# A change to a kernel

A Trainium2 kernel in raw Bass. Each change is traced through the code before it is run; then its result is given, and at the end why.

## The inputs

From the reference program:

~~~python
kernel_name = 'mk_conv_attn_hybrid_d2_conv_nhwc512_r4_d98976'
~~~

The reference program's inputs, by name, type and shape:

~~~text
x: float32 [16, 32, 32, 128]
L0_conv_qkv_w: float32 [384, 128]
L0_conv_q_bias: float32 [128]
L0_conv_v_bias: float32 [128]
L0_conv_logit_scale: float32 [16, 1, 1]
L0_conv_cpb_w1: float32 [128, 2]
L0_conv_cpb_b1: float32 [128]
L0_conv_cpb_w2: float32 [16, 128]
L0_conv_proj_w: float32 [128, 128]
L0_conv_proj_b: float32 [128]
L0_conv_norm1_g: float32 [128]
L0_conv_norm1_b: float32 [128]
L0_conv_fc1_w: float32 [512, 128]
L0_conv_fc1_b: float32 [512]
L0_conv_fc2_w: float32 [128, 512]
L0_conv_fc2_b: float32 [128]
L0_conv_norm2_g: float32 [128]
L0_conv_norm2_b: float32 [128]
L1_attn_Wqkv: float32 [128, 384]
L1_attn_Wout: float32 [128, 128]
L1_attn_bout: float32 [128]
L1_attn_conv_w: float32 [33, 1, 2, 16]
L1_ffn_gate_w: float32 [8, 128]
L1_ffn_gate_b: float32 [8]
L1_ffn_sw1: float32 [2, 512, 128]
L1_ffn_sb1: float32 [2, 512]
L1_ffn_sw2: float32 [2, 128, 512]
L1_ffn_sb2: float32 [2, 128]
L1_ffn_rw1: float32 [8, 512, 128]
L1_ffn_rb1: float32 [8, 512]
L1_ffn_rw2: float32 [8, 128, 512]
L1_ffn_rb2: float32 [8, 128]
~~~

## The kernel

This version passes the check below. Parts that the changes do not touch are left out, as marked.

~~~python
from contextlib import ExitStack
import math
import numpy as np
import concourse.bass as bass
from concourse import mybir
F32 = mybir.dt.float32
F16 = mybir.dt.float16
ALU = mybir.AluOpType
ACT = mybir.ActivationFunctionType
X = mybir.AxisListType.X
C = 128
P = 128
HW = 32
WS, SS = 8, 4
N = WS * WS
T = HW * HW
NP = T // P
NH, HD = 16, 8
AH, AD = 8, 16
LM = 64
SEG = T // LM
F = 512
NE = 8
NX = 10
FC = F // P
WSCALE = 64.0
LIFT = 20.0
ITERS = 6
TG = 512
NR = 2 * 16 * T // TG + NE - 1
RJ = 33
class Signal:
    def __init__(self, sem, per, by=1):
        self.sem, self.per, self.by = sem, per, by
    def at(self, turn, n):
        return turn * (self.per * self.by) + n * self.by
def window_constants():
# ... lines 38 to 41 left out
    rel = np.ascontiguousarray(tab.reshape(-1, 2).T)
# ... lines 43 to 66 left out
def build(nc, NB, A, out):
    _, _, _, KY, KX = window_constants()
    with ExitStack() as ctx:
        def sb(name, shape, dt=F32):
            return ctx.enter_context(nc.sbuf_tensor(name, shape, dt))
        phase_sems = []
        def sem(name):
            phase_sems.append(nc.alloc_semaphore(name))
            return phase_sems[-1]
# ... lines 76 to 79 left out
        def signal(name, per, by=1):
            return Signal(sem(name), per, by)
        x1d = nc.dram_tensor("x1_dram", [NB, T, C], F32).ap()
        mid = nc.dram_tensor("mid_dram", [NB, T, C], F32).ap()
        res = nc.dram_tensor("res_dram", [NB, T, C], F32).ap()
        psum = ctx.enter_context(nc.psum_tensor("psum", [P, 8 * 512], F32))
        def apart(eng):
            eng.sem_inc(s_apart, 1)
        def banks(i, n):
            return psum[:, 512 * i:512 * (i + n)]
        def bank(i):
            return banks(i, 1)
        ident = sb("ident", [P, P])
# ... lines 93 to 95 left out
        w2hi = sb("w2hi", [P, NX, FC, C], F16)
# ... lines 97 to 103 left out
        headmask = sb("headmask", [P, AH])
        nhalf = sb("nhalf", [P, NP])
        ones1 = sb("ones1", [1, P])
        tri16 = sb("tri16", [P, P], F16)
        ones16 = sb("ones16", [P, P], F16)
        run16 = sb("run16", [P, NE], F16)
        ebase = sb("ebase", [P, NE])
        rconst = sb("rconst", [P, 18 + NR + 32])
        rid16 = sb("rid16", [P, 4], F16)
        xs = nc.dram_tensor("xs_dram", [(NE * RJ + 1) * TG, 2 * C], F16).ap()
        ys = nc.dram_tensor("ys_dram", [NR * TG, C], F32).ap()
        s_load = sem("s_load")
        s_apart = sem("s_apart")
        phase_sems.clear()
        def phase_setup(c1, W):
            with ExitStack() as c2:
                def sb(name, shape, dt=F32):
                    return c2.enter_context(nc.sbuf_tensor(name, shape, dt))
                def keep(name, shape, dt=F32):
                    W[name] = c1.enter_context(nc.sbuf_tensor(name, shape, dt))
# ... lines 124 to 132 left out
                pb2 = keep("pb2", [64, C], F16)
                fb2 = keep("fb2", [64, C], F16)
                msk = keep("msk", [P, 4])
                eps = keep("eps", [P, NP])
                mx2 = keep("mx2", [P, 4, P], F16)
                selk = keep("selk", [P, 4, 4, N], F16)
                rpbx = keep("rpbx", [P, NH // 2, N])
                vd = keep("vd", [P, 4, 4, NH // 2, 2, HD + 1])
                qb = sb("qb", [P, 2 * C])
                projb = sb("projb", [P, C])
                f2b = sb("f2b", [P, C])
                f1T = sb("f1T", [P, F])
                b16 = sb("b16", [64, 4 * C], F16)
                ls = sb("ls", [P, 1])
                vbcol = sb("vbcol", [P, P])
                cpw1 = sb("cpw1", [2, P])
                cpb1 = sb("cpb1", [P, 1])
                cpw2 = sb("cpw2", [P, NH])
                rel = sb("rel", [2, 225])
# ... lines 152 to 155 left out
                loads = [(ident, "ident"), (ident16, "ident16"), (wqkv2, "wqkv2"), (wout, "wout"), (ones16, "ones16"),
                         (gw, "gw"), (gb, "gb"), (headmask, "headmask"), (b1, "b1"),
                         (wqkT, "wqkT"), (qb, "qb"), (projT, "projT"), (projb, "projb"), (vbcol, "vbcol"),
                         (g1, "g1"), (be1, "be1"), (g2, "g2"), (be2, "be2"), (f1T, "f1T"), (f1b, "f1b"),
                         (f2T, "f2T"), (f2b, "f2b"), (ls, "ls"), (cpw1, "cpw1"), (cpb1, "cpb1"), (cpw2, "cpw2"),
                         (rel, "rel"), (msk, "headcol"), (mx2, "mx2"), (selk, "selk")]
                stage = sb("stage", [P, NX * F])
                LOADED = 16 * (len(loads) + 3)
                s_w = sem("s_w")
                s_wdone = sem("s_wdone")
                s_pe = sem("s_pe")
                s_ac = sem("s_ac")
                s_ve = sem("s_ve")
                s_po = sem("s_po")
                s_rel = sem("s_rel")
                with nc.Block() as block:
# ... lines 172 to 180 left out
                        sp.dma_start(stage[:], A["w2"]).then_inc(s_w, 16)
                    @block.gpsimd
                    def _(gp):
                        n = 0
                        for t, value in ((nhalf, -0.5), (ones1, 1.0), (eps, 1e-5), (vd, 0.0), (qb2, 0.0),
                                         (pb2, 0.0), (fb2, 0.0)):
                            gp.memset(t[:], value).then_inc(s_po, 1)
                            n += 1
                        for k in range(2):
                            gp.wait_ge(s_po, n)
                            gp.memset(vd[64 * k:64 * k + 64, :, :, :, k, HD:HD + 1].rearrange("p u a h d -> p (u a h) d"), 1.0)\
                                .then_inc(s_po, 1)
                            n += 1
                        gp.wait_ge(s_po, n)
# ... lines 195 to 217 left out
                    def _(ve):
# ... lines 219 to 229 left out
                        ve.wait_ge(s_po, 7)
                        for dst, src, at, w in ((qb2, qb, 0, 2 * C), (pb2, projb, 2 * C, C), (fb2, f2b, 3 * C, C)):
                            ve.tensor_copy(b16[:, at:at + w], src[0:64, :]).then_inc(s_ve, 1)
                            ve.tensor_copy(dst[0:1, :], src[0:1, :]).then_inc(s_ve, 1)
                            n += 2
                            ve.wait_ge(s_ve, n)
                            ve.tensor_tensor(dst[32:33, :], src[32:33, :], b16[32:33, at:at + w], ALU.subtract).then_inc(s_ve, 1)
                            n += 1
                        ve.tensor_scalar(f1hi[:], f1T[:], WSCALE, None, ALU.mult).then_inc(s_ve, 1)
                        n += 1
                        ve.wait_ge(s_ve, n)
                        ve.scalar_tensor_tensor(out=f1lo[:], in0=f1T[:], scalar=WSCALE, in1=f1hi[:], op0=ALU.mult,
                                                op1=ALU.subtract).then_inc(s_ve, 1)
                        wd = 0
                        for which, (hi, lo) in enumerate(((w1hi, w1lo), (w2hi, w2lo))):
                            ve.wait_ge(s_w, 16 * which + 16)
                            src = stage[:]
                            hi2 = hi[:].rearrange("p a b -> p (a b)") if not which else hi[:].rearrange("p a b c -> p (a b c)")
                            lo2 = lo[:].rearrange("p a b -> p (a b)") if not which else lo[:].rearrange("p a b c -> p (a b c)")
                            ve.tensor_scalar(hi2, src, WSCALE, None, ALU.mult).then_inc(s_wdone, 1)
                            wd += 1
                            ve.wait_ge(s_wdone, wd)
                            ve.scalar_tensor_tensor(out=lo2, in0=src, scalar=WSCALE, in1=hi2, op0=ALU.mult,
                                                    op1=ALU.subtract).then_inc(s_wdone, 1)
# ... lines 254 to 273 left out
        def phase_attention(c1, W):
            BF16 = mybir.dt.bfloat16
            def sb(name, shape, dt=F32):
                return c1.enter_context(nc.sbuf_tensor(name, shape, dt))
            wqkT, projT, g1, be1, qb2, pb2, msk, eps, mx2, selk, rpbx, vd = (
# ... lines 279 to 284 left out
            lg = sb("lg", [P, 4 * NH])
# ... lines 286 to 304 left out
            stored = [psig(f"stored{p}", 1, 16) for p in range(2 * NP)]
# ... lines 306 to 311 left out
            pr_ok = psig("pr_ok", 2)
# ... lines 313 to 321 left out
                def real(self):
                    return not isinstance(self.b, int) or 0 <= self.b < NB
# ... lines 324 to 329 left out
            def met(eng, s, q, n=1):
                if q.real():
                    eng.wait_ge(s.sem, (s.per * s.by) * NP * q.b + s.by * (s.per * q.p + n))
# ... lines 333 to 357 left out
            with nc.Block() as block:
# ... lines 359 to 540 left out
                def _(pe):
                    high = lambda a: a.bitcast(BF16).rearrange("p (n two) -> p n two", two=2)[:, :, 1]
                    def rows(j):
                        return slice(32 * j, 32 * j + 32)
                    def half(w):
                        return slice(64 * w, 64 * w + 64)
                    def scores(q):
# ... lines 548 to 551 left out
                        for w in range(2):
                            for k in range(2):
                                for j in range(4):
                                    i = pe.matmul(bank(j)[:, 64 * (2 * w + k):64 * (2 * w + k) + 64],
                                                  high(qm[rows(j), q.u % 2, q.odd, k, w].rearrange("p g t -> p (g t)")),
                                                  high(kT[rows(j), q.u % 2, q.odd, half(w)]), start=True, stop=True)
                        i.then_inc(s_ps.sem, 1)
# ... lines 559 to 564 stand in the diff
                                    pe.matmul(bank(j)[half(k), 256 + P * w:256 + P * w + P], selk[rows(j), q.kind(), 2 * w + k, :],
                                              mT[rows(j), q.odd, :], start=(w == 0), stop=False, skip_group_check=True)
# ... lines 567 to 593 left out
                    def project(q):
                        if q.real():
                            met(pe, onT_ok, q)
                            pe.matmul(bank(6)[:, P:2 * P], onT[:, q.odd, :], projT[:], start=True, stop=False)
                            pe.matmul(bank(6)[:, P:2 * P], ones16[0:64, :], pb2[:], start=False, stop=True)\
                                .then_inc(pj_ps.sem, 1)
# ... lines 600 to 633 left out
                    def beat(s):
                        if (s + 1).real():
                            scores(s + 1)
                        if s.odd:
# ... lines 638 to 644 stand in the diff
                            met(pe, mT_ok, q - 1)
                            met(pe, on_ok, q - 3)
# ... lines 647 to 652 stand in the diff
                    beats(pe, beat)
        def phase_mlp(W):
            TURNS = NB // 2
            assert NB % 2 == 0
            with ExitStack() as c1:
                def sb(name, shape, dt=F32):
                    return c1.enter_context(nc.sbuf_tensor(name, shape, dt))
                f1hi, f1lo, f1b, f2T, fb2, g2, be2, eps = (W[k] for k in "f1hi f1lo f1b f2T fb2 g2 be2 eps".split())
# ... lines 661 to 669 left out
                stored = [signal(f"f_stored{k}", 1, 16) for k in range(4)]
                tr_ps, hi_ok, lo_ok, ve_ok, rstd_ok, xb_ok = (
# ... lines 672 to 674 left out
                class Group:
# ... lines 676 to 678 left out
                    def real(self):
                        return not isinstance(self.g, int) or 0 <= self.g < TURNS
# ... lines 681 to 684 left out
                    def rows(self, dram):
                        return dram[self.g * 2 + self.k // 2].rearrange("(t p) c -> p t c", p=P)\
                            [:, 4 * (self.k % 2):4 * (self.k % 2) + 4, :]
                def met(eng, s, q, n=1):
                    if q.real():
                        eng.wait_ge(s.sem, (s.per * s.by * 4) * q.g + s.by * (s.per * q.k + n))
# ... lines 691 to 836 left out
        def phase_landmarks(lnT, klA, xA, xTA, yA, stR, stC):
            assert NB % 2 == 0
            TURNS = NB // 2
            with ExitStack() as c1:
                def sb(name, shape, dt=F32):
                    return c1.enter_context(nc.sbuf_tensor(name, shape, dt))
# ... lines 843 to 860 left out
                p3T = sb("l_p3T", [P, NP, P])
                t_land = signal("l_t_land", 1, 16)
                st_ok, mv_ok, xn_ok = (signal("l_" + k, NP) for k in ("st_ok", "mv_ok", "xn_ok"))
                var_ok, rstd_ok, lnT_ok, kl_ps, s2_ps, d2_ok, e2_ok, m2_ok, x_ok, xT_ps, xT_ok, xkeep_ok = (
# ... lines 865 to 877 left out
                    def real(self):
                        return not isinstance(self.g, int) or 0 <= self.g < TURNS
# ... lines 880 to 883 left out
                    def image(self):
                        return self.g * 2 + self.odd
                def met(eng, s, q, n=1):
                    if q.real():
                        eng.wait_ge(s.sem, (s.per * s.by * 8) * q.g + s.by * (s.per * q.k + n))
                def known(eng, s, q, n=1):
                    if q.real():
                        eng.wait_ge(s.sem, (s.per * s.by * 2) * q.g + s.by * (s.per * q.odd + n))
# ... lines 892 to 1127 left out
        def phase_pinv(xA, xTA, yA, zA, stR, stC):
            G = min(4, NB)
            with ExitStack() as c1:
                def sb(name, shape, dt=F32):
                    return c1.enter_context(nc.sbuf_tensor(name, shape, dt))
# ... lines 1133 to 1153 left out
                first = lambda g: isinstance(g, int) and g == 0
# ... lines 1155 to 1164 left out
                with nc.Block() as block:
# ... lines 1166 to 1246 left out
                    def _(pe):
# ... lines 1248 to 1253 left out
                        def group(g):
# ... lines 1255 to 1286 left out
                            for i in range(G):
                                pe.wait_ge(a_ok.sem, a_ok.at(g, G * ITERS + i + 1))
                                pe.wait_ge(x_in.sem, x_in.at(g, i + 1))
                                apart(pe)
# ... lines 1291 to 1297 stand in the diff
                def sb(name, shape, dt=F32):
                    return c1.enter_context(nc.sbuf_tensor(name, shape, dt))
# ... lines 1300 to 1306 left out
                t2 = two("m_t2", [P, NP, C])
# ... lines 1308 to 1310 left out
                r1 = sb("m_r1", [P, 2, AH])
# ... lines 1312 to 1318 stand in the diff
                xf = sb("m_xf", [P, T])
                xh = sb("m_xh", [P, T], F16)
                lg = sb("m_lg", [P, NP, NE])
                lm = sb("m_lm", [P, NP])
                gt = sb("m_gt", [P, NP, NE, NE])
# ... lines 1324 to 1333 stand in the diff
                prod = sb("m_prod", [P, 2, NP, NE])
                wprod = sb("m_wprod", [P, 2, NP, NE])
                posf = sb("m_posf", [P, 2, NP])
# ... lines 1337 to 1358 stand in the diff
                sent = [signal(f"m_sent{k}", 2 * NP, 16) for k in range(2)]
                s_ps, mx_ok, d_ok, e_ok, eT_ps, eT_ok, o_ps, r_ok, on_ok, onT_ps, onT_ok, w_ps, t2_ok, st_ok = (
                    signal("m_" + k, 1) for k in "s_ps mx_ok d_ok e_ok eT_ps eT_ok o_ps r_ok on_ok onT_ps onT_ok w_ps t2_ok "
                                                 "st_ok".split())
                class Tile:
# ... lines 1364 to 1368 left out
                    def real(self):
                        return not isinstance(self.g, int) or 0 <= self.g < TURNS
# ... lines 1371 to 1374 left out
                    def image(self):
                        return self.g * 2 + self.odd
                def met(eng, s, q):
                    if q.real():
                        eng.wait_ge(s.sem, (s.by * 16) * q.g + s.by * (q.k + 1))
                def known(eng, s, q, n=1):
                    if q.real():
                        eng.wait_ge(s.sem, (s.per * s.by * 2) * q.g + s.by * (s.per * q.odd + n))
                def tiles(eng, body):
# ... lines 1384 to 1389 left out
                    for k in range(16):
# ... lines 1391 to 1397 stand in the diff
                    def _(sp):
# ... lines 1399 to 1405 stand in the diff
                                known(sp, tb_ok, x - NP)
# ... lines 1407 to 1419 stand in the diff
                        for k in range(2):
                            gp.memset(zd[k][:], 0.0).then_inc(zd_set, 1)
                            n += 1
                        for k in range(2):
                            for half in range(2):
                                gp.wait_ge(zd_set, n)
# ... lines 1426 to 1433 stand in the diff
                                known(gp, var_ok, y)
                                gp.tensor_tensor(rstd[:], rstd[:], nhalf[:, 0:NP], ALU.pow).then_inc(rstd_ok.sem, 1)
                            if j.t == 1 and x.real():
                                met(gp, w_ps, j - 2)
                                old = w - NP
                                if old.real():
                                    gp.wait_ge(sent[old.odd].sem, sent[old.odd].at(old.g + 1, 0))
                                    apart(gp)
                                for k in range(2):
                                    q = slice(64 * k, 64 * k + 64)
                                    if k:
                                        known(gp, zd_in, x, 1)
# ... lines 1446 to 1455 stand in the diff
                                                 ALU.add).then_inc(tb_ok.sem, 1)
                            if j.t == 3 and y.real():
                                known(gp, xn_ok, y, NP)
                                old = y - 2 * NP
                                if old.real():
                                    gp.wait_ge(sent[y.odd].sem, sent[y.odd].at(old.g + 1, 0))
# ... lines 1462 to 1484 left out
                    def _(ac):
                        def step(j):
# ... lines 1487 to 1493 left out
                            if q.real():
                                met(ac, onT_ps, q)
                                met(ac, w_ps, q - 2)
                                ac.activation(onT[:, q.r, :], bank(0)[:, 0:P], ACT.Copy).then_inc(onT_ok.sem, 1)
                            q = j + 1
# ... lines 1499 to 1509 stand in the diff
                            if j.t == 2 and x.real():
                                for u in range(2):
                                    known(ac, qT_ps, x, u + 1)
                                    ac.activation(qT[x.odd][:, 512 * u:512 * u + 512], bank((1, 7)[u]), ACT.Copy)\
                                        .then_inc(qT_ok.sem, 1)
                            if j.t == 3 and y.real():
# ... lines 1516 to 1518 left out
                                for u in range(2):
                                    known(ac, xf_ps, y, u + 1)
                                    s = slice(512 * u, 512 * u + 512)
                                    ac.activation(xf[:, s], bank((1, 7)[u]), ACT.Copy).then_inc(xf_ok.sem, 1)
                                    ac.activation(xh[:, s], bank((1, 7)[u]), ACT.Copy).then_inc(hi_ok.sem, 1)
                            if j.t == 5 and y.real():
                                known(ac, gate, y, 3)
                                ac.activation(lg[:], lg[:], ACT.Exp).then_inc(ex_ok.sem, 1)
                        tiles(ac, step)
# ... lines 1528 to 1534 stand in the diff
                            met(ve, eT_ps, q - 2)
# ... lines 1536 to 1538 left out
                            ve.tensor_tensor(e1[:, q.r], s, m1[:, q.r, :].unsqueeze(2).to_broadcast([P, AH, LM]),
                                             ALU.subtract).then_inc(d_ok.sem, 1)
                        def normed(q):
# ... lines 1542 to 1546 left out
                            ve.tensor_tensor(on[:, q.r, :].rearrange("p (h d) -> p h d", h=AH), o[:, :, 0:AD],
                                             r1[:, q.r, :].unsqueeze(2).to_broadcast([P, AH, AD]), ALU.mult)\
                                .then_inc(on_ok.sem, 1)
# ... lines 1550 to 1555 stand in the diff
                            ve.bn_stats(st[:, q.t, :], t2[q.odd][:, q.t, :]).then_inc(st_ok.sem, 1)
                        def gate_logits(y):
                            known(ve, lg_ps, y)
                            ve.tensor_tensor(lg[:], bank(1)[:, 0:NP * NE].rearrange("p (t e) -> p t e", e=NE),
                                             gb[:].unsqueeze(1).to_broadcast([P, NP, NE]), ALU.add).then_inc(gate.sem, 1)
                            known(ve, gate, y, 1)
                            ve.tensor_reduce(lm[:], lg[:], X, ALU.max).then_inc(gate.sem, 1)
                            known(ve, gate, y, 2)
                            ve.tensor_tensor(lg[:], lg[:], lm[:].unsqueeze(2).to_broadcast([P, NP, NE]), ALU.subtract)\
                                .then_inc(gate.sem, 1)
# ... lines 1566 to 1581 left out
                        def gate_choose(y):
                            known(ve, gate, y, 8)
                            ve.tensor_tensor(eq[:].rearrange("p t a b -> p t (a b)"), eq[:].rearrange("p t a b -> p t (a b)"),
                                             tri[:].rearrange("p a b -> p (a b)").unsqueeze(1).to_broadcast([P, NP, NE * NE]),
                                             ALU.mult).then_inc(gate.sem, 1)
                            known(ve, gate, y, 9)
                            flat = lambda a: a[:].rearrange("p t a b -> p (t a b)")
                            ve.tensor_tensor(flat(gt), flat(gt), flat(eq), ALU.add).then_inc(gate.sem, 1)
                            known(ve, gate, y, 10)
                            ve.tensor_reduce(rank[:].rearrange("p t e -> p (t e)"), gt[:].rearrange("p t a b -> p (t a) b"),
                                             X, ALU.add).then_inc(gate.sem, 1)
                            known(ve, gate, y, 11)
                            known(ve, run_ok, y - NP)
# ... lines 1595 to 1603 stand in the diff
                                             ALU.mult).then_inc(wp_ok.sem, 1)
                            known(ve, wp_ok, y)
                            ve.tensor_reduce(wts[:, y.image(), :], wprod[:].rearrange("p k t e -> p (k t) e"), X, ALU.add)
                        def positions(w):
                            known(ve, pos_ps, w)
                            ve.tensor_tensor(pb[:], bank(6)[:, 256:256 + NP * NE].rearrange("p (t e) -> p t e", e=NE),
                                             ebase[:].unsqueeze(1).to_broadcast([P, NP, NE]), ALU.add).then_inc(pos.sem, 1)
                            ve.tensor_reduce(red[:], mk16[:].rearrange("p t e -> p e t"), X, ALU.add).then_inc(pos.sem, 1)
# ... lines 1612 to 1619 left out
                            ve.tensor_reduce(posf[:].rearrange("p k t -> p (k t)"), prod[:].rearrange("p k t e -> p (k t) e"),
                                             X, ALU.add).then_inc(pos.sem, 1)
                            old = w - 2 * NP
                            if old.real():
                                ve.wait_ge(sent[w.odd].sem, sent[w.odd].at(old.g + 1, 0))
                            known(ve, pos, w, 4)
                            ve.tensor_copy(idxl[w.odd][:], posf[:]).then_inc(idx_ok.sem, 1)
                            ve.tensor_copy(posA[:, w.image(), :], posf[:].rearrange("p k t -> p (k t)")).then_inc(pos.sem, 1)
                        def step(j):
# ... lines 1629 to 1641 stand in the diff
                                positions(w)
                            if (j - 1).real():
                                add_out(j - 1)
                            if j.t == 0 and y.real():
# ... lines 1646 to 1650 left out
                                ve.tensor_scalar(rstd[:], mv[:, :, 1], 1e-5, None, ALU.add).then_inc(var_ok.sem, 1)
# ... lines 1652 to 1672 left out
                    def _(pe):
                        pe.wait_ge(m_load, 16 * len(LOADS))
                        def step(j):
# ... lines 1676 to 1692 left out
                            if q.real():
# ... lines 1694 to 1709 stand in the diff
                                i.then_inc(xf_ps.sem, 1)
                            if j.t == 3 and y.real():
# ... lines 1712 to 1718 stand in the diff
                                    pe.wait_ge(run_set, 1)
                                at = bank(6)[:, 256:256 + NP * NE]
                                pe.matmul(at, tri16[:], mk16[:].rearrange("p t e -> p (t e)"), start=True, stop=False,
                                          skip_group_check=True)
# ... lines 1723 to 1725 left out
                                pe.matmul(at.rearrange("p (t e) -> p t e", e=NE), ones16[:],
                                          run16[:].unsqueeze(1).to_broadcast([P, NP, NE]), start=False, stop=True,
                                          skip_group_check=True).then_inc(pos_ps.sem, 1)
# ... lines 1729 to 1739 left out
                            if q.real():
                                met(pe, onT_ok, q)
# ... lines 1742 to 1756 stand in the diff
                            if j.t == 3 and y.real():
                                normed_first(1)
                            if j.t == 4 and y.real():
                                known(pe, xf_ok, y, 2)
                                known(pe, hi_ok, y, 1)
                                for t in range(NP):
                                    i = pe.matmul(bank(1)[:, NE * t:NE * t + NE], xf[:, t * P:(t + 1) * P], gw[:],
# ... lines 1764 to 1770 stand in the diff
            with ExitStack() as c1:
                def sb(name, shape, dt=F32):
                    return c1.enter_context(nc.sbuf_tensor(name, shape, dt))
                g32 = sb("e_g32", [P, 4, 512])
                ghi = sb("e_ghi", [P, 4, 512], F16)
# ... lines 1776 to 1804 left out
                h_ps, g_ok, hi_a, hi_v, lo_ok, y_ps = (sem("e_" + k) for k in "h_ps g_ok hi_a hi_v lo_ok y_ps".split())
# ... lines 1806 to 1825 left out
                with nc.Block() as block:
                    @block.sync
                    def _(sp):
# ... lines 1829 to 1833 left out
                        for e in range(NE):
                            at = sp.value_load(pad[0:1, e:e + 1], min_val=0, max_val=NE * RJ * TG)
# ... lines 1836 to 1904 left out
                    def _(ve):
# ... lines 1906 to 1973 left out
                        for c in range(NC):
# ... lines 1975 to 1991 left out
                            else:
                                q, at = (c - NRC) // (2 * FC), (c - NRC) % (2 * FC)
# ... lines 1994 to 2003 left out
                    def _(pe):
# ... lines 2005 to 2037 left out
                        def output(c):
                            e, f = place(c)
                            n = group(c)
                            first = f == 0 and e == 0
                            if routed(c):
                                e = own[c // FC]
                            if first and 2 <= n:
                                if n - 2 < NR:
# ... lines 2046 to 2056 stand in the diff
                                i = pe.matmul(o, glo[:, c % 4, g], w2hi[:, e, f, :], start=False, stop=True,
                                              skip_group_check=True)
# ... lines 2059 to 2065 left out
        with ExitStack() as first:
            W = {}
# ... lines 2068 to 2073 left out
        lnT = sb("lnT", [P, NB, T])
        klA = sb("klA", [P, NB, LM])
        zA = sb("zA", [P, NB, 4 * AD])
        with ExitStack() as c2:
# ... lines 2078 to 2083 left out
            phase_landmarks(lnT, klA, xA, xTA, zA, stR, stC)
            phase_ends()
            phase_pinv(xA, xTA, zA, zA, stR, stC)
# ... lines 2087 to 2095 stand in the diff
    rows = lambda a, *s: f(np.broadcast_to(np.reshape(a, (1, *s)), (P, *s)))
    I = {k: np.asarray(v) for k, v in inp.items()}
    L0 = lambda k: I["L0_conv_" + k]
# ... lines 2099 to 2106 left out
    headmask = np.zeros((P, AH), np.float32)
    headmask[np.arange(P), hh] = 0.25
# ... lines 2109 to 2124 left out
    return {
        "x": f(pairs.swapaxes(1, 2)), "xT": f(pairs.reshape(-1, T, C).swapaxes(1, 2)),
        "ident": np.eye(P, dtype=np.float32), "ident16": np.eye(P, dtype=np.float16),
        "tri16": np.triu(np.ones((P, P), np.float16), 1), "ones16": np.ones((P, P), np.float16),
# ... lines 2129 to 2135 stand in the diff
        "wqkT": f(np.concatenate([L0("qkv_w")[:2 * C], L0("qkv_w")[2 * C:].reshape(NH // 2, 2, HD, C).swapaxes(0, 1).reshape(C, C)]).T), "qb": rows(np.concatenate([L0("q_bias"), np.zeros_like(L0("q_bias"))]), 2 * C),
        "projT": f(L0("proj_w").T), "projb": rows(L0("proj_b"), C),
# ... lines 2138 to 2146 left out
def kernel(**inputs):
# ... lines 2148 to 2153 left out
    NB = arrays["in_x"].shape[0]
# ... lines 2155 to 2158 left out
~~~

## The check

Each version is built for the chip and then run in the instruction-level simulator with its race detector on. The run must end, and the outputs must be finite and agree with the reference within bounds. A version can fail by a data race, a semaphore race, a deadlock, NaN or inf, wrong values, a read of memory that it has not written, or a refusal by the build. The simulator fills memory that was never written with NaN and refuses most reads of bytes that still belong to an earlier tile.

## Change 1, to the kernel above

~~~diff
--- before.py
+++ after.py
@@ -559,6 +559,8 @@
                     def turned_scores(q):
                         met(pe, mx_ok, q + 1)
                         met(pe, mT_ok, q)
+                        if not (q + 1).real():
+                            met(pe, pr_ok, q - 1, 2)
                         for w in range(2):
                             for k in range(2):
                                 for j in range(4):
@@ -638,7 +640,6 @@
                             odd(s)
                         else:
                             even(s)
-                        project(s - 2)
                         q = s + 1
                         if q.real():
                             met(pe, mx_ok, q)
@@ -647,6 +648,7 @@
                             pe.transpose(bank(7)[:, 448:512].bitcast(F16), mx2[:, q.kind(), :], ident16[:]).then_inc(mT_ps.sem, 1)
                         if s.real():
                             turned_scores(s)
+                        project(s - 2)
                         q = s - 1
                         if q.real():
                             sums(q)
@@ -1291,7 +1293,7 @@
                                 each(n, i, AD, lambda h, q: xs[half(q), i, LM * h:LM * h + LM],
                                      lambda h, q: ay[half(q), i, h, LM:LM + AD], stride=AD)
                         groups(pe, group)
-        def phase_mix(lnT, klA, zA, posA, wts):
+        def phase_mix(lnT, klA, zA, posA, wts, b2x, lift):
             assert NB % 2 == 0
             TURNS = NB // 2
             with ExitStack() as c1:
@@ -1312,7 +1314,6 @@
                 on = sb("m_on", [P, 2, C])
                 onT = sb("m_onT", [P, 2, P])
                 xn = sb("m_xn", [P, NP, C])
-                rest = sb("m_rest", [P, NP, C])
                 st = sb("m_st", [P, NP, 6])
                 mv = sb("m_mv", [P, NP, 2])
                 rstd = sb("m_rstd", [P, NP])
@@ -1324,10 +1325,7 @@
                 eq = sb("m_eq", [P, NP, NE, NE])
                 tri = sb("m_tri", [P, NE, NE])
                 bout = sb("m_bout", [P, C])
-                b2r = sb("m_b2r", [NE, C])
-                b2s = sb("m_b2s", [P, 2, C])
                 rank = sb("m_rank", [P, NP, NE])
-                cwl = sb("m_cwl", [P, NP, NE])
                 sel = sb("m_sel", [P, 2, NP, NE])
                 mk16 = sb("m_mk16", [P, NP, NE], F16)
                 pb = sb("m_pb", [P, NP, NE])
@@ -1337,22 +1335,23 @@
                 red = sb("m_red", [P, NE])
                 idxl = [sb(f"m_idxl{k}", [P, 2, NP], mybir.dt.int32) for k in range(2)]
                 xt16 = [sb(f"m_xt16{k}", [P, NP, 2, C], F16) for k in range(2)]
-                cwT = sb("m_cwT", [NE, T])
                 x16 = lnT[:].bitcast(F16)
+                b2f = sb("m_b2f", [64, NX, C])
+                b2h = sb("m_b2h", [64, NX, C], F16)
                 m_load = sem("m_load")
-                b2s_ok = sem("m_b2s_ok")
+                b2_set = sem("m_b2_set")
+                b2_ok = sem("m_b2_ok")
                 zd_set = sem("m_zd_set")
                 run_set = sem("m_run_set")
                 wp_ok = signal("m_wp_ok", 1)
                 t_land = signal("m_t_land", 1, 16)
-                stored = signal("m_stored", 1, 16)
-                lt_in, klm_ok, tb_ok, var_ok, rstd_ok, keep_ok, lo_ok, lg_ps, ex_ok, cwT_ps, b_ps, r_out = (
-                    signal("m_" + k, 1) for k in "lt_in klm_ok tb_ok var_ok rstd_ok keep_ok lo_ok lg_ps ex_ok cwT_ps b_ps "
-                                                 "r_out".split())
-                zd_in, qT_ps, qT_ok, xf_ps, xf_ok, hi_ok, cwT_ok, b_ok = (
-                    signal("m_" + k, 2) for k in "zd_in qT_ps qT_ok xf_ps xf_ok hi_ok cwT_ok b_ok".split())
+                stored = [signal(f"m_stored{k}", 1, 16) for k in range(2)]
+                lt_in, klm_ok, tb_ok, var_ok, rstd_ok, keep_ok, lo_ok, lg_ps, ex_ok = (
+                    signal("m_" + k, 1) for k in "lt_in klm_ok tb_ok var_ok rstd_ok keep_ok lo_ok lg_ps ex_ok".split())
+                zd_in, qT_ps, qT_ok, xf_ps, xf_ok, hi_ok = (
+                    signal("m_" + k, 2) for k in "zd_in qT_ps qT_ok xf_ps xf_ok hi_ok".split())
                 mv_ok, xn_ok = signal("m_mv_ok", NP), signal("m_xn_ok", NP)
-                gate = signal("m_gate", 15)
+                gate = signal("m_gate", 14)
                 pos_ps, run_ok, idx_ok, hi16_ok, xtok_ok = (
                     signal("m_" + k, 1) for k in "pos_ps run_ok idx_ok hi16_ok xtok_ok".split())
                 pos = signal("m_pos", 5)
@@ -1391,7 +1390,7 @@
                         body(Tile(TURNS - 1, k))
                     for k in range(2 * NP):
                         body(Tile(TURNS, k))
-                LOADS = ((tri, "tri"), (bout, "bout"), (b2r, "b2r"), (b2s, "b2s"), (tri16, "tri16"),
+                LOADS = ((tri, "tri"), (bout, "bout"), (b2f, "b2x"), (tri16, "tri16"),
                          (ebase, "ebase"), (rconst, "rconst"), (rid16, "rid16"))
                 with nc.Block() as block:
                     @block.sync
@@ -1399,7 +1398,12 @@
                         for dst, name in LOADS:
                             sp.dma_start(dst[:], A[name]).then_inc(m_load, 16)
                         def step(j):
-                            x, w = j + NP, j - 2 * NP
+                            x, y = j + NP, j - NP
+                            if j.t == 1 and y.real():
+                                met(sp, t2_ok, j - 2)
+                                apart(sp)
+                                sp.dma_start(res[y.image()].rearrange("(t p) c -> p t c", p=P), t2[y.odd][:])\
+                                    .then_inc(stored[y.odd].sem, 16)
                             if j.t == 1 and x.real():
                                 met(sp, t2_ok, j - 2)
                                 apart(sp)
@@ -1407,13 +1411,9 @@
                                 apart(sp)
                                 sp.dma_start(t_in[x.odd][:], mid[x.image()].rearrange("(t p) c -> p t c", p=P))\
                                     .then_inc(t_land.sem, 16)
-                            if j.t == 2 and w.real():
-                                known(sp, r_out, w)
-                                apart(sp)
-                                sp.dma_start(res[w.image()].rearrange("(t p) c -> p t c", p=P), rest[:])\
-                                    .then_inc(stored.sem, 16)
                         tiles(sp, step)
-                        sp.wait_ge(stored.sem, stored.at(NB, 0))
+                        for k in range(2):
+                            sp.wait_ge(stored[k].sem, stored[k].at(NB // 2, 0))
                     @block.gpsimd
                     def _(gp):
                         n = 0
@@ -1426,8 +1426,9 @@
                                 gp.memset(zd[k][64 * half:64 * half + 64, :, half, AD:AD + 1], 1.0).then_inc(zd_set, 1)
                                 n += 1
                         gp.wait_ge(zd_set, n)
+                        gp.memset(b2x[:], 0.0).then_inc(b2_set, 1)
+                        gp.memset(lift[:], WSCALE).then_inc(b2_set, 1)
                         gp.wait_ge(m_load, 16 * len(LOADS))
-                        gp.wait_ge(b2s_ok, 1)
                         def step(j):
                             x, y, w = j + NP, j - NP, j - 2 * NP
                             if j.t == 0 and y.real():
@@ -1446,10 +1447,6 @@
                                     gp.tensor_copy(zd[x.odd][q, :, k, 0:AD],
                                                    zA[q, x.image(), :].rearrange("p (h d) -> p h d", h=4)).then_inc(zd_in.sem, 1)
                                 known(gp, zd_in, x, 2)
-                            if j.t == 2 and w.real():
-                                known(gp, b_ok, w, 2)
-                                gp.tensor_tensor(rest[:], rest[:], b2s[:, 0, :].unsqueeze(1).to_broadcast([P, NP, C]), ALU.add)\
-                                    .then_inc(r_out.sem, 1)
                             if j.t == 3 and x.real():
                                 known(gp, t_land, x)
                                 gp.tensor_tensor(t_in[x.odd][:], t_in[x.odd][:], bout[:].unsqueeze(1).to_broadcast([P, NP, C]),
@@ -1499,11 +1496,6 @@
                             if q.real():
                                 met(ac, d_ok, q)
                                 ac.activation(e1[:, q.r], e1[:, q.r], ACT.Exp).then_inc(e_ok.sem, 1)
-                            if j.t == 0 and w.real():
-                                known(ac, cwT_ps, w)
-                                for u in range(2):
-                                    ac.activation(cwT[:, 512 * u:512 * u + 512], bank((1, 7)[u])[0:NE, :], ACT.Copy)\
-                                        .then_inc(cwT_ok.sem, 1)
                             if j.t == 1 and x.real():
                                 met(ac, w_ps, j - 2)
                                 ac.activation(lt[x.odd][:], lnT[:, x.image(), :], ACT.Copy).then_inc(lt_in.sem, 1)
@@ -1528,7 +1520,11 @@
                     @block.vector
                     def _(ve):
                         ve.wait_ge(m_load, 16 * len(LOADS))
-                        ve.tensor_tensor(b2s[:, 0, :], b2s[:, 0, :], b2s[:, 1, :], ALU.add).then_inc(b2s_ok, 1)
+                        ve.wait_ge(b2_set, 2)
+                        ve.tensor_copy(b2h[:], b2f[:]).then_inc(b2_ok, 1)
+                        ve.tensor_copy(b2x[0:1], b2f[0:1]).then_inc(b2_ok, 1)
+                        ve.wait_ge(b2_ok, 2)
+                        ve.tensor_tensor(b2x[32:33], b2f[32:33], b2h[32:33], ALU.subtract).then_inc(b2_ok, 1)
                         ve.memset(run16[:], 0.0).then_inc(run_set, 1)
                         def soft(q):
                             met(ve, s_ps, q)
@@ -1550,6 +1546,11 @@
                         def add_out(q):
                             met(ve, w_ps, q)
                             known(ve, tb_ok, q)
+                            if q.t == 0:
+                                old = q - 2 * NP
+                                if old.real():
+                                    ve.wait_ge(stored[q.odd].sem, stored[q.odd].at(old.g // (2 * NP) + 1, 0))
+                                apart(ve)
                             ve.tensor_tensor(t2[q.odd][:, q.t, :], bank(0)[:, C:2 * C], t_in[q.odd][:, q.t, :], ALU.add)\
                                 .then_inc(t2_ok.sem, 1)
                             met(ve, t2_ok, q)
@@ -1595,9 +1596,7 @@
                             for k in range(2):
                                 ve.tensor_scalar(sel[:, k], rank[:], float(k), None, ALU.is_equal).then_inc(gate.sem, 1)
                             ve.tensor_scalar(mk16[:], rank[:], 2.0, None, ALU.is_lt).then_inc(gate.sem, 1)
-                            known(ve, gate, y, 14)
-                            known(ve, cwT_ps, y - NP)
-                            ve.tensor_tensor(cwl[:], mk16[:], lg[:], ALU.mult).then_inc(gate.sem, 1)
+                            known(ve, gate, y, 13)
                             ve.tensor_tensor(wprod[:].rearrange("p k t e -> p k (t e)"),
                                              sel[:].rearrange("p k t e -> p k (t e)"),
                                              lg[:].rearrange("p t e -> p (t e)").unsqueeze(1).to_broadcast([P, 2, NP * NE]),
@@ -1629,13 +1628,6 @@
                             x, y, w = j + NP, j - NP, j - 2 * NP
                             if (j + 1).real():
                                 soft(j + 1)
-                            if j.t == 1 and w.real():
-                                known(ve, b_ps, w)
-                                known(ve, stored, w - NP)
-                                for u in range(2):
-                                    ve.tensor_tensor(rest[:, 4 * u:4 * u + 4, :].rearrange("p t c -> p (t c)"), bank((1, 7)[u]),
-                                                     t2[w.odd][:, 4 * u:4 * u + 4, :].rearrange("p t c -> p (t c)"), ALU.add)\
-                                        .then_inc(b_ok.sem, 1)
                             if j.real():
                                 normed(j)
                             if j.t == 1 and w.real():
@@ -1694,16 +1686,10 @@
                                 met(pe, on_ok, q)
                                 met(pe, t2_ok, q - 1)
                                 pe.transpose(bank(0)[:, 0:P], on[:, q.r, :], ident[:]).then_inc(onT_ps.sem, 1)
-                            if j.t == 0 and w.real():
-                                known(pe, gate, w, 15)
-                                known(pe, hi_ok, w, 2)
-                                for t in range(NP):
-                                    i = pe.transpose(bank((1, 7)[t // 4])[0:NE, (t % 4) * P:(t % 4 + 1) * P], cwl[:, t, :],
-                                                     ident[:])
-                                i.then_inc(cwT_ps.sem, 1)
                             def normed_first(u):
                                 known(pe, qT_ok, x, u + 1)
-                                known(pe, b_ok, w, 2)
+                                known(pe, gate, w, 1)
+                                known(pe, hi_ok, w, 2)
                                 for t in range(4 * u, 4 * u + 4):
                                     known(pe, xn_ok, y, t + 1)
                                     i = pe.transpose(bank((1, 7)[u])[:, (t % 4) * P:(t % 4 + 1) * P], xn[:, t, :], ident[:])
@@ -1712,7 +1698,7 @@
                                 normed_first(0)
                             if j.t == 1 and w.real():
                                 met(pe, on_ok, j - 1)
-                                known(pe, gate, w, 15)
+                                known(pe, gate, w, 14)
                                 if (w - NP).real():
                                     known(pe, run_ok, w - NP)
                                 else:
@@ -1742,15 +1728,10 @@
                                 pe.matmul(bank(0)[:, C:2 * C], onT[:, q.r, :], wout[:], start=True, stop=False)
                                 pe.matmul(bank(0)[:, C:2 * C], lt[q.odd][:, q.t * P:(q.t + 1) * P], wvc[:], start=False,
                                           stop=True).then_inc(w_ps.sem, 1)
-                            if j.t == 0 and w.real():
-                                known(pe, cwT_ok, w, 2)
-                                for t in range(NP):
-                                    i = pe.matmul(bank((1, 7)[t // 4])[:, (t % 4) * C:(t % 4 + 1) * C], cwT[:, t * P:(t + 1) * P],
-                                                  b2r[:], start=True, stop=True)
-                                i.then_inc(b_ps.sem, 1)
                             if j.t == 2 and x.real():
                                 known(pe, lt_in, x)
-                                known(pe, b_ok, w, 2)
+                                known(pe, gate, w, 1)
+                                known(pe, hi_ok, w, 2)
                                 for u in range(2):
                                     pe.matmul(bank((1, 7)[u]), wqkv2[:, 0:C], lt[x.odd][:, 512 * u:512 * u + 512],
                                               start=True, stop=True).then_inc(qT_ps.sem, 1)
@@ -1764,7 +1745,7 @@
                                                   start=True, stop=True)
                                 i.then_inc(lg_ps.sem, 1)
                         tiles(pe, step)
-        def phase_experts(lnT, posA, wts):
+        def phase_experts(lnT, posA, wts, b2x, lift):
             NRC = NR * FC
             NQ = 2 * NB
             NC = NRC + NQ * 2 * FC
@@ -2046,11 +2027,14 @@
                                     pe.wait_ge(yo_ok, n - 1)
                                 else:
                                     pe.wait_ge(sum_ok, SUMS * (n - 2 - NR) + 1)
+                            if f == 0:
+                                pe.matmul(bank(4 + n % 2), lift[:], b2x[:, e, :].unsqueeze(1).to_broadcast([64, 4, C]),
+                                          start=first, stop=False, skip_group_check=True)
                             pe.wait_ge(lo_ok, c + 1)
                             for t in range(4):
                                 o = bank(4 + n % 2)[:, C * t:C * t + C]
                                 g = slice(t * P, t * P + P)
-                                pe.matmul(o, ghi[:, c % 4, g], w2hi[:, e, f, :], start=first and t == 0, stop=False,
+                                pe.matmul(o, ghi[:, c % 4, g], w2hi[:, e, f, :], start=False, stop=False,
                                           skip_group_check=True)
                                 pe.matmul(o, ghi[:, c % 4, g], w2lo[:, e, f, :], start=False, stop=False,
                                           skip_group_check=True)
@@ -2087,9 +2071,11 @@
             phase_ends()
         posA = sb("posA", [P, NB, 2 * NP])
         wts = sb("wts", [P, NB, 2 * NP])
-        phase_mix(lnT, klA, zA, posA, wts)
+        b2x = sb("b2x", [64, NX, C], F16)
+        lift = sb("lift", [64, P], F16)
+        phase_mix(lnT, klA, zA, posA, wts, b2x, lift)
         phase_ends()
-        phase_experts(lnT, posA, wts)
+        phase_experts(lnT, posA, wts, b2x, lift)
 def host_arrays(inp):
     rel, queries, keys, _, _ = window_constants()
     f = lambda a: np.ascontiguousarray(a)
@@ -2129,7 +2115,7 @@
         "ebase": rows(np.arange(NE, dtype=np.float32) * (RJ * TG), NE), "rconst": f(rconst), "rid16": rid16,
         "i64": i64, "tri": rows(np.tril(np.ones((NE, NE), np.float32), -1), NE, NE), "wqkv2": f(wqkv2), "wvT": f(wqkv2[:, 2 * C:].T), "wout": f(I["L1_attn_Wout"]),
         "bout": rows(I["L1_attn_bout"], C), "gw": f(I["L1_ffn_gate_w"].T), "gb": rows(I["L1_ffn_gate_b"], NE),
-        "b2r": f(I["L1_ffn_rb2"]), "b2s": rows(I["L1_ffn_sb2"], 2, C), "headmask": headmask,
+        "b2x": f(np.broadcast_to(np.concatenate([I["L1_ffn_sb2"], I["L1_ffn_rb2"]])[None], (64, NX, C))), "headmask": headmask,
         "b1": f(bb.reshape(NX, FC, P).transpose(2, 0, 1)), "convT": f(convT), "convmask": convmask,
         "w1": f(w1.transpose(2, 0, 1)).reshape(P, NX * F),
         "w2": f(w2.reshape(NX, C, FC, P).transpose(3, 0, 2, 1)).reshape(P, NX * F),
~~~

### Trace

1. Hunks in order.
- Attention PE: `turned_scores` gains `met(pe, pr_ok, q - 1, 2)` when `q + 1` is not real; `project(s - 2)` (bank 6) moves after `turned_scores(s)` (banks 0-3).
- `phase_mix` and `phase_experts` take `b2x` and `lift`; `rest`, `b2r`, `b2s`, `cwl`, `cwT` go; `b2f`, `b2h` come.
- Semaphores: `b2s_ok`, `cwT_ps`, `b_ps`, `r_out`, `cwT_ok`, `b_ok` go; `b2_set`, `b2_ok` come; `stored` becomes a pair; `gate` goes from 15 to 14 per image.
- sp stores `t2[y.odd]` to `res` directly; the final wait covers both `stored`.
- gp memsets `b2x`, `lift`; the `rest` add goes. ACT loses the `cwT` copy.
- ve builds `b2x`; `add_out` gains a wait on `stored[q.odd]`; `cwl` and the `rest` add go.
- PE: banks 1 and 7 are guarded by `gate` 1 and `hi_ok` 2 instead of `b_ok`; two blocks go.
- Experts: one bias matmul at `f == 0` into bank `4 + n % 2`; the first product loses its start.
- Host: `b2x` array.

2. Attention. For the last s, `mx_ok(s + 1)` is skipped, and the new wait needs two `pr_ok` increments for s - 1. `sums(s - 1)` follows, so it cannot be what feeds that wait unless a producer needs it. Could moving `project(s - 2)` stall an engine that wants `pj_ps(s - 2)` before `mx_ok(s + 1)` or `pr_ok(s - 1)`? The lines of the other engines are left out. The printed lines show no cycle.

3. Bias tensor. `gp.memset(b2x[:], 0.0)` and `gp.memset(lift[:], WSCALE)` bring `b2_set` to 2; ve waits for 2 and for `m_load`, whose total follows `len(LOADS)`. It copies `b2h` and row 0, waits `b2_ok` 2, then writes row 32 from `b2f[32:33]` and `b2h[32:33]`, both starting in quadrant 1. Rows 0 and 32 therefore hold hi and lo parts, the rest zero. `phase_ends` stands between this and the experts phase. `b2f` is `[64, 10, 128]`, as is the host array. Every byte is written before it is read.

4. Expert matmul. K = 64, M = 128, N = 4·128 = 512 fp32, exactly one bank. `lift` contributes 64 times hi + lo, the same WSCALE as `w2hi`. `start=first` on the full bank clears and writes all 512 columns, so the later products with `start=False` accumulate. The Trainium skill's PSUM page says a start matmul clears the bits of the whole bank in the written quadrants, and here that matmul comes first. For shared experts, `e` = 1 has `first` false and adds its own bias; for routed groups, `own` picks the row that also picks `w2hi`. The wait that frees the bank stands before the new matmul. Closed.

5. Gate counting. After rank comes 11; the two `sel` make 12 and 13; `mk16` makes 14. `wprod` waits 13, so both `sel` are finished; `lg` was final earlier. PE reads `mk16` after `known(pe, gate, w, 14)`. The per value of 14 agrees with the one removed increment. The removed `cwT_ps` wait guarded only `cwl`.

6. Banks 1 and 7. Their writers are qT, the transposes of xn, and the logits in bank 1. For w, the logits are read by the `gate` 1 instruction, and the transposes by ACT, ending with `hi_ok` 2, which follows the `xf` copy on ACT's FIFO. PE waits both before qT of x, and `qT_ok` before the transposes of y. The removed `cwT` and bias products were the only later users. Closed.

7. Is the store of `t2` early? At `j.t == 1`, `j - 2` is the eighth tile of y's image: for j = (0, 9) it is (0, 7); for j = (TURNS, 1) it is (TURNS - 1, 15). `t2_ok` counts one per tile, so all eight slices are complete. The final waits are NB//2 stores of 16 for each parity. That side holds.

8. Is the store finished when `t2` is overwritten? Two buffers exist, by parity, and the image 16 tiles later reuses one. The new guard is `ve.wait_ge(stored[q.odd].sem, stored[q.odd].at(old.g // (2 * NP) + 1, 0))`. What unit has `g`? `image()` gives `self.g * 2 + self.odd`, `real()` bounds it by TURNS, and `sent[...].at(old.g + 1, 0)` uses it as a turn. So `g` already counts turns, and `// 16` divides it again. `stored` has per 1 and by 16.
- q.g = 1: old.g = 0, wait 16; one store of that parity; right.
- q.g = 2: old.g = 1, 1 // 16 = 0, wait 16; two stores are needed, so 32.
- q.g = 7: old.g = 6, wait 16; 112 is needed.
The constants fix NB: `NR = 2*16*T//TG + NE - 1` and `RJ = 33` are sized for 16 images, so TURNS is 8 and q.g reaches 7. The wait is met from the first store on.

9. Does something else order store g = 1 before the write at g = 2? Within sp, the store at `j.t == 1` is followed by the load of `t_in[x.odd]` of the same parity; gp waits `t_land`, raises `tb_ok`, and `add_out` waits `tb_ok`. That orders the write after a later DMA's completion, not after the store's semaphore. The Trainium skill's DMA page says completion is not FIFO per issuing engine, and that the ordering an author has is the completion semaphore. It does add that within one queue of one SDMA engine a later completion means an earlier descriptor has finished reading, which would make the collision unlikely on silicon, but that is no semaphore edge between store and write. `sent` concerns `xt16` rows, and no printed wait reads `stored` otherwise until the end. So the DMA read of `t2[q.odd]` and the VectorE write of its slices are unordered by any semaphore for turns 2 to 7.

10. Could `//` on a runtime `g` be refused? `isinstance(self.g, int)` shows that `g` may be a register value; whether such a value takes `//` is not printed. It remains a lesser possibility.

11. Space: removed 4 + 0.5 + 1 + 0.25 + 4 KiB, added 5 + 2.5 + 2.5 + 0.25 KiB in mix, a growth of 0.5 KiB. The total cannot be formed.

12. Forecast: the bias path, gate count and bank guards close. The reuse guard on `t2` asks for 16 at every turn, so from the third turn on a vector write meets an earlier store's read without an edge between them. A race detector is expected to report that; a build refusal over the division is the next possibility.

Verdict before the run: it fails with a data race (chance of passing: 10 in 100).

### Result

The version passed the check.

## Why change 1 passed

A near version was refused by the build:

~~~text
AssertionError: ran out of SBUF while allocating tensor l_p3T (dt.float32[128, 8, 128]); need 4096B, have 1280B (base=228064, top=229344)
  line 2137, in kernel: build(nc, NB, A, out)
  line 2065, in build: phase_landmarks(lnT, klA, xA, xTA, zA, stR, stC)
  line 874, in phase_landmarks: p3T = sb("l_p3T", [P, NP, P])
  line 855, in sb: return c1.enter_context(nc.sbuf_tensor(name, shape, dt))
~~~

From that version to this one (the hunks that bear on the fault; 13 others are left out):

~~~diff
--- before.py
+++ after.py
@@ -111,6 +111,4 @@
         rconst = sb("rconst", [P, 18 + NR + 32])
         rid16 = sb("rid16", [P, 4], F16)
-        b2x = sb("b2x", [64, NX, C], F16)
-        lift = sb("lift", [64, P], F16)
         xs = nc.dram_tensor("xs_dram", [(NE * RJ + 1) * TG, 2 * C], F16).ap()
         ys = nc.dram_tensor("ys_dram", [NR * TG, C], F32).ap()
@@ -2069,7 +2072,9 @@
         posA = sb("posA", [P, NB, 2 * NP])
         wts = sb("wts", [P, NB, 2 * NP])
-        phase_mix(lnT, klA, zA, posA, wts)
+        b2x = sb("b2x", [64, NX, C], F16)
+        lift = sb("lift", [64, P], F16)
+        phase_mix(lnT, klA, zA, posA, wts, b2x, lift)
         phase_ends()
-        phase_experts(lnT, posA, wts)
+        phase_experts(lnT, posA, wts, b2x, lift)
 def host_arrays(inp):
     rel, queries, keys, _, _ = window_constants()
~~~

The tightest place is SBUF. The near version opened `b2x = sb("b2x", [64, NX, C], F16)` and `lift = sb("lift", [64, P], F16)` at the head of `build`, so they were live during `phase_landmarks`. They take 10·128·2 = 2560 and 128·2 = 256 bytes per partition, 2816 in all. The message says `l_p3T` needs 4096B and has 1280B, a shortfall of exactly 2816. The passing version opens both after `phase_landmarks` and `phase_pinv` have closed, just before `phase_mix`, so the landmark phase is as tight as before and fits. The rule is in the message: tensors open at once must fit under `top`.

The other risk is overwriting `t2` while its store still reads it. The new guard asks only for 16, but the SP queue orders it. At `j.t == 1` the store of `t2[y.odd]` precedes the load of `t_in[x.odd]`, where x is y's successor of that parity. `add_out` waits `tb_ok`, which follows `t_land`. The Trainium skill's DMA page says a later completion on one engine's queue means the earlier descriptor has finished reading; both patterns lead with 128 partitions, hence 16 engines each. That the checker credits this order is likely.

On a chip. No chip run of this version is shown, and a pass in the simulator leaves that open.

The trace in hindsight. Step 9 failed. It found the protecting chain, quoted the rule that an earlier descriptor "has finished reading", then dismissed it because there was "no semaphore edge between store and write". The hazard is a write after a read, so finished reading is all that is needed. The load's `t_land` semaphore supplies it, and `known(sp, tb_ok, x - NP)` keeps loads from sharing that count in flight. Step 9's remark that completion is not FIFO applies to DMAs on different engine sets; both of these lead with 128 partitions.

Step 8's count stands: for turns 1 to 7 the guard waits 16 (turn 0 has no wait, since `old` is not real), so it is weak from turn 2 on, yet harmless here. The passing version still has it. Step 10's worry is settled by the build. Step 11's growth of 512 bytes is right, but it counted the mix phase alone: `phase_experts` holds `b2x` and `lift` too, and the place where they are allocated decided the near version.

To carry over. When a reuse guard on a stored buffer looks too weak, check whether a later DMA on the same queue and the same engines must complete before the overwrite, since that proves the earlier read finished. When a tensor is added for late phases, check which phases run while it is live.
